# A change to a kernel

A Trainium2 kernel in raw Bass. Each change is traced through the code before it is run; then its result is given, and at the end why.

## The inputs

From the reference program:

~~~python
kernel_name = 'mk_xattn_seq_d2_seqx_r8_39a634'
~~~

The reference program's inputs, by name, type and shape:

~~~text
x: float32 [16, 64, 256]
ctx_2048: float32 [16, 64, 256]
mask_BxS2_bf1: bool [16, 64]
L0_xattn_w_qk: float32 [64, 64]
L0_xattn_w_v: float32 [64, 64]
L0_xattn_b_v: float32 [64]
L0_xattn_w_t: float32 [64, 64]
L0_xattn_b_t: float32 [64]
L1_xattn_ln1_w: float32 [256]
L1_xattn_ln1_b: float32 [256]
L1_xattn_q_w: float32 [256, 256]
L1_xattn_q_b: float32 [256]
L1_xattn_k_w: float32 [256, 256]
L1_xattn_k_b: float32 [256]
L1_xattn_v_w: float32 [256, 256]
L1_xattn_v_b: float32 [256]
L1_xattn_cproj_w: float32 [256, 256]
L1_xattn_cproj_b: float32 [256]
L1_xattn_ln2_w: float32 [256]
L1_xattn_ln2_b: float32 [256]
L1_xattn_fc_w: float32 [256, 1024]
L1_xattn_fc_b: float32 [1024]
L1_xattn_proj_w: float32 [1024, 256]
L1_xattn_proj_b: float32 [256]
~~~

## The kernel

This version passes the check below.

~~~python
from contextlib import ExitStack
import concourse.bass as bass
from concourse import mybir
F32 = mybir.dt.float32
F32R = mybir.dt.float32r
U8 = mybir.dt.uint8
ALU = mybir.AluOpType
ACT = mybir.ActivationFunctionType
AX = mybir.AxisListType
P = 128
BANK = 512
EXP_LN_SET = 6
FLOAT_MIN = -3.4028234663852886e38
LN_EPS = 1e-5
COLSUM_EPS = 1e-7
LN1_W, LN1_B, Q_B, K_B, V_B, LN2_W, LN2_B = range(0, 14, 2)
FC_B = 14
L0_BV, L0_BT = 22, 23
VEC_ROWS = 24
def xattn_two_layers(nc, A, out):
    B, C, D = A["x"].shape
    H = 16
    HD = D // H
    FF = A["L1_xattn_fc_w"].shape[1]
    N = B // 2
    HALVES = 2
    NH = N // HALVES
    TOK = NH * P
    G = D // P
    J = P // (2 * HD)
    HP = G * J
    M = FF // P
    SCALE = float(HD) ** -0.5
    W = 2 * BANK
    WPARTS = 2 * G * FF // W
    with ExitStack() as ctx:
        def sb(name, shape, dt=F32):
            return ctx.enter_context(nc.sbuf_tensor(name, shape, dt))
        def sem(name):
            return ctx.enter_context(nc.semaphore(name))
        wqk = sb("wqk", [P, C])
        wv0 = sb("wv0", [P, C])
        wt0 = sb("wt0", [P, C])
        gram = sb("gram", [P, P])
        wtT = sb("wtT", [P, P])
        wtvT = sb("wtvT", [P, P])
        bv_cols = sb("bv_cols", [P, P])
        wtbv = sb("wtbv", [P, P])
        ident = sb("ident", [P, P])
        ones = sb("ones", [P, P])
        vec0_rows = sb("vec0_rows", [VEC_ROWS - L0_BV, P])
        vec_rows = sb("vec_rows", [L0_BV, P])
        vec = sb("vec", [P, VEC_ROWS])
        parity = sb("parity", [P, 2])
        half_power = sb("half_power", [P, 1])
        wq = sb("wq", [P, G, D])
        wk = sb("wk", [P, G, D])
        wv = sb("wv", [P, G, D])
        wc = sb("wc", [P, G, D])
        wstage = sb("wstage", [P, W])
        wfc = [sb("wfc_hi", [P, G, FF], F32R), sb("wfc_lo", [P, G, FF], F32R)]
        wpj = [sb("wpj_hi", [P, M, D], F32R), sb("wpj_lo", [P, M, D], F32R)]
        cproj_b = sb("cproj_b", [P, D])
        proj_b = sb("proj_b", [P, D])
        mask8 = sb("mask8", [P, N, C], U8)
        maskadd = sb("maskadd", [P, N, C])
        rows = sb("rows", [P, N, D])
        ys = sb("ys", [P, N, D])
        ctxT = sb("ctxT", [P, G, TOK])
        keys = sb("keys", [P, G, 2, N * P])
        vals = sb("vals", [P, N, 2, HP, 2 * HD])
        gx = sb("gx", [P, 2, D])
        uext = sb("uext", [P, 2, 2, 3 * C])
        us = sb("us", [P, 2, 2, 2, P])
        att = sb("att", [P, 2, 2, 2, D])
        nmax = sb("nmax", [P, 2, 2, 2])
        rsum = sb("rsum", [P, 2, 2, 2])
        rinv = sb("rinv", [P, 2, 2, 2])
        csln = sb("csln", [P, D])
        csinv = sb("csinv", [P, D])
        mixn = sb("mixn", [P, D])
        rin = sb("rin", [P, 2, D])
        rout = sb("rout", [P, D])
        stats = sb("stats", [P, 6])
        mv = sb("mv", [P, 2, 2])
        vareps = sb("vareps", [P, 1])
        rstd = sb("rstd", [P, 1])
        xn = sb("xn", [P, 2, D])
        x1T = sb("x1T", [P, G, TOK])
        queries = sb("queries", [P, G, N * P])
        probs = sb("probs", [P, 2, G * BANK])
        smax = sb("smax", [P, H])
        psums = sb("psums", [P, 2, H])
        pinv = sb("pinv", [P, 2, H])
        prT = sb("prT", [P, HP, P])
        hdT = sb("hdT", [P, G, P])
        hn = sb("hn", [P, 2, D])
        hidf = sb("hidf", [P, G, P])
        hidT = [sb("hidT_hi", [P, G, N * P], F32R), sb("hidT_lo", [P, G, N * P], F32R)]
        act_ff = ys[:, 0:4, :].rearrange("p (k a) d -> p k (a d)", k=2)
        ff = [sb("ff_hi", [P, M, TOK], F32R), sb("ff_lo", [P, M, TOK], F32R)]
        psum = ctx.enter_context(nc.psum_tensor("psum", [P, 8, BANK], F32))
        PROJ0, ENERGY, MIX, WTX, TURN, FILL = 0, 1, 3, 5, 6, 7
        MLP_BANKS = [4, 5, 4, 5]
        SETUP_WT, SETUP_GRAM, SETUP_WTV, SETUP_VEC0, SETUP_WTBV, SETUP_VEC = 6, 5, 3, 4, 4, 6
        PROBST, HEADS = 4, 6
        wt_loaded, wqk_loaded, wv0_loaded = sem("wt_loaded"), sem("wqk_loaded"), sem("wv0_loaded")
        vec0_loaded, vec_loaded = sem("vec0_loaded"), sem("vec_loaded")
        x_loaded = [sem(f"x_loaded{i}") for i in range(3)]
        y_loaded = [sem(f"y_loaded{i}") for i in range(3)]
        w_loaded = {k: sem("w_loaded_" + k) for k in ("k", "v", "q", "c", "part", "cb", "pb", "mask")}
        diag_zeroed, ones_ready, ident_ready, zeros_ready = map(sem, ("diag_zeroed", "ones_ready", "ident_ready",
                                                                      "zeros_ready"))
        vec0_turned, vec0_ready, vec_turned, vec_ready, wt_turned, wt_ready = map(sem, (
            "vec0_turned", "vec0_ready", "vec_turned", "vec_ready", "wt_turned", "wt_ready"))
        bv_ready, gram_made, gram_ready, wtv_made, wtv_ready, wtbv_made, wtbv_ready = map(sem, (
            "bv_ready", "gram_made", "gram_ready", "wtv_made", "wtv_ready", "wtbv_made", "wtbv_ready"))
        mask_ready, parity_ready, stored = map(sem, ("mask_ready", "parity_ready", "stored"))
        S = {k: sem(k) for k in (
            "part_hi part_lo ctx_turned ctx_ready keys_made keys_ready values_made values_ready "
            "proj_made proj_ready energy_made energy_max energy_exp rowsum_inv scaled_u mixed wtx_made colsum_ln "
            "colsum_inv mix_normed relu_in relu_out x1_ready x1_stats x1_meanvar x1_vareps x1_rstd x1_normed x1_turned "
            "x1t_ready queries_made queries_ready x1_plus_bias scores_made scores_masked scores_max scores_shifted "
            "probs_exp probs_sum probs_inv probs_ready probs_turned probst_ready heads_made heads_ready attn_made "
            "hidden_ready hid_stats hid_meanvar hid_vareps hid_rstd hid_normed hid_turned hidf_ready hid_hi hid_lo "
            "hid_plus_bias fc_made gelu_ready ff_hi ff_lo mlp_made out_ready").split()}
        def wait(eng, name, count):
            if count > 0:
                eng.wait_ge(S[name], count)
        def bank(n):
            return psum[:, n, :]
        def halfbank(n, k):
            return psum[:, n, k * D:(k + 1) * D]
        def col(i):
            return vec[:, i:i + 1]
        def pairs(t, a, b):
            return t[2 * a:2 * b].rearrange("(n e) c m -> (e c) n m", e=2)
        LOADS = [(0, 1), (1, NH), (NH, N)]
        def landed(eng, sems, n):
            for (a, b), s in zip(LOADS, sems):
                if a <= n < b:
                    eng.wait_ge(s, 16)
        scores_ps = psum[:, 0:J, 0:G * P]
        probsT_ps = psum[:, PROBST:PROBST + 2, :].rearrange("p a (b t) -> p (a b) t", t=P)
        AT = N + 1
        STEPS = range(-1, AT + N + 3)
        UNITS = [(kind, h, i) for h in range(HALVES) for kind in ("ctx", "keys", "values") for i in range(2)]
        FILL_A = {-1: 0, 0: 1, 1: 3, 2: 5, 3: 6, 4: 8, 5: 9, 6: 10, 7: 11}
        FILL_B = {0: 2, 1: 4, 3: 7}
        QUERIES = {7: 0, 11: 1}
        WARM_UP = 6
        SPLIT = {1: 0, 2: 1, 4: 2, 6: 3}
        MLP = {AT + 7: [("fc", 0), ("fc", 1)], AT + 7.3: [("fc", 2), ("fc", 3)], AT + 8: [("fc", 4), ("fc", 5)],
               AT + 8.3: [("fc", 6), ("fc", 7)], AT + 9: [("pj", 0), ("pj", 1)], AT + 9.3: [],
               AT + 10: [("pj", 2), ("pj", 3)], AT + 10.3: []}
        def units(at, t):
            return [UNITS[at[t]]] if t in at else []
        block = ctx.enter_context(nc.Block())
        def load_vec(eng, layer, name, at, done):
            v = A[f"L{layer}_xattn_" + name]
            if layer == 0:
                dst = vec0_rows[at - L0_BV:at - L0_BV + 1, :].rearrange("r (e c) -> r e c", e=2)
                src = v.rearrange("(r o c) -> r o c", r=1, o=1).broadcast_to([1, 2, C])
            else:
                dst, src = vec_rows[at:at + v.shape[0] // P, :], v.rearrange("(r p) -> r p", p=P)
            eng.dma_start(dst, src).then_inc(done, 16)
        def load_twice(eng, name, w, done):
            src = A["L0_xattn_" + name].rearrange("(o c) m -> o c m", o=1).broadcast_to([2, C, C])
            eng.dma_start(w[:], src).then_inc(done, 16)
        def load_weight(eng, name, w, s):
            eng.dma_start(w[:], A["L1_xattn_" + name].rearrange("(g p) n -> p g n", p=P)).then_inc(w_loaded[s], 16)
        def load_pairs(eng, name, dst, sems, i):
            a, b = LOADS[i]
            eng.dma_start(dst[:, a:b, :], pairs(A[name], a, b)).then_inc(sems[i], 16)
        @block.sync
        def _(sp):
            load_twice(sp, "w_t", wt0, wt_loaded)
            load_twice(sp, "w_v", wv0, wv0_loaded)
            load_pairs(sp, "x", rows, x_loaded, 0)
            load_pairs(sp, "x", rows, x_loaded, 1)
            load_weight(sp, "k_w", wk, "k")
            for name, at in (("ln1_w", LN1_W), ("ln1_b", LN1_B), ("q_b", Q_B), ("k_b", K_B), ("v_b", V_B),
                             ("ln2_w", LN2_W), ("ln2_b", LN2_B), ("fc_b", FC_B)):
                load_vec(sp, 1, name, at, vec_loaded)
            load_weight(sp, "v_w", wv, "v")
            load_pairs(sp, "ctx_2048", ys, y_loaded, 2)
            load_pairs(sp, "x", rows, x_loaded, 2)
            load_weight(sp, "q_w", wq, "q")
            load_weight(sp, "cproj_w", wc, "c")
            fc = A["L1_xattn_fc_w"].rearrange("(g p) n -> g p n", p=P)
            pj = A["L1_xattn_proj_w"].rearrange("(a m p) n -> a p m n", p=P, m=W // D)
            for c in range(WPARTS):
                wait(sp, "part_lo", c)
                if c < G:
                    sp.dma_start(wstage[:], fc[c]).then_inc(w_loaded["part"], 16)
                else:
                    sp.dma_start(wstage[:].rearrange("p (m n) -> p m n", n=D), pj[c - G]
                                 ).then_inc(w_loaded["part"], 16)
            for n in range(N):
                wait(sp, "out_ready", n + 1)
                sp.dma_start(pairs(out, n, n + 1), rows[:, n:n + 1, :]).then_inc(stored, 16)
            sp.wait_ge(stored, N * 16)
        @block.gpsimd
        def _(pool):
            pool.memset(ones[:], 1.0).then_inc(ones_ready, 1)
            pool.wait_ge(ones_ready, 1)
            pool.affine_select(out=ident[:], in_=ones[:], compare_op=ALU.is_equal, fill=0.0, base=0,
                               pattern=[[-1, P]], channel_multiplier=1).then_inc(ident_ready, 1)
            load_vec(pool, 0, "b_v", L0_BV, vec0_loaded)
            load_vec(pool, 0, "b_t", L0_BT, vec0_loaded)
            pool.memset(half_power[:], -0.5).then_inc(zeros_ready, 1)
            pool.memset(uext[:], 1.0).then_inc(zeros_ready, 1)
            pool.memset(vals[:], 0.0).then_inc(zeros_ready, 1)
            for e in range(2):
                src = A["mask_BxS2_bf1"].rearrange("(n e) k -> e n k", e=2)[e:e + 1].broadcast_to([C, N, C])
                pool.dma_start(mask8[e * C:(e + 1) * C, :, :], src).then_inc(w_loaded["mask"], 16)
            pool.wait_ge(zeros_ready, 3)
            def inverse_std(name, n, meanvar):
                wait(pool, name + "_meanvar", n + 1)
                pool.tensor_scalar(vareps[:], meanvar[:, n % 2, 1:2], LN_EPS, 1.0, ALU.add,
                                   ALU.mult).then_inc(S[name + "_vareps"], 1)
                wait(pool, name + "_vareps", n + 1)
                pool.tensor_tensor(rstd[:], vareps[:], half_power[:], ALU.pow).then_inc(S[name + "_rstd"], 1)
                wait(pool, name + "_rstd", n + 1)
            for t in STEPS:
                n = t - 2
                if 0 <= n < N:
                    wait(pool, "relu_out", n + 1)
                    pool.tensor_tensor(rows[:, n, :], rows[:, n, :], rout[:], ALU.add).then_inc(S["x1_ready"], 1)
                n = t
                if 0 <= n < N:
                    for e in range(2):
                        wait(pool, "rowsum_inv", 2 * n + e + 1)
                        wait(pool, "mixed", 2 * (n - 2) + e + 1)
                        for j in range(2):
                            pool.tensor_scalar(us[:, n % 2, e, j, :], uext[:, n % 2, j, e * C:e * C + P],
                                               rinv[:, n % 2, e, j:j + 1], 1.0, ALU.mult,
                                               ALU.mult).then_inc(S["scaled_u"], 1)
                if t == 0:
                    for name, w, s in (("cproj_b", cproj_b, "cb"), ("proj_b", proj_b, "pb")):
                        src = A["L1_xattn_" + name].rearrange("(o d) -> o d", o=1).broadcast_to([P, D])
                        pool.dma_start(w[:], src).then_inc(w_loaded[s], 16)
                n = t - 2
                if 0 <= n < N:
                    inverse_std("x1", n, mv)
                    wait(pool, "x1_turned", n - 1)
                    pool.tensor_scalar(xn[:, n % 2, :], rows[:, n, :], mv[:, n % 2, 0:1], rstd[:, 0:1], ALU.subtract,
                                       ALU.mult).then_inc(S["x1_normed"], 1)
                    if n == 0:
                        pool.wait_ge(w_loaded["cb"], 16)
                        pool.wait_ge(w_loaded["pb"], 16)
                    wait(pool, "x1_normed", n + 1)
                    pool.tensor_tensor(rows[:, n, :], rows[:, n, :], cproj_b[:], ALU.add).then_inc(S["x1_plus_bias"], 1)
                if t in SPLIT:
                    c = SPLIT[t]
                    wait(pool, "part_hi", c + 1)
                    hi, lo = (wfc, wpj)[c // G]
                    k = c % G
                    hi, lo = (x[:, k, :] if c < G else x[:, k * (W // D):(k + 1) * (W // D), :] for x in (hi, lo))
                    src = wstage[:] if c < G else wstage[:].rearrange("p (m n) -> p m n", n=D)
                    pool.tensor_tensor(lo, src, hi.bitcast(F32), ALU.subtract).then_inc(S["part_lo"], 1)
                n = t - AT - 2
                if 0 <= n < N:
                    inverse_std("hid", n, mv)
                    wait(pool, "hid_turned", n - 1)
                    pool.tensor_scalar(hn[:, n % 2, :], rows[:, n, :], mv[:, n % 2, 0:1], rstd[:, 0:1], ALU.subtract,
                                       ALU.mult).then_inc(S["hid_normed"], 1)
                    wait(pool, "hid_normed", n + 1)
                    pool.tensor_tensor(rows[:, n, :], rows[:, n, :], proj_b[:], ALU.add).then_inc(S["hid_plus_bias"], 1)
                n = t - AT - 3
                if 0 <= n < N:
                    wait(pool, "hid_hi", n + 1)
                    cols = slice(n * P, (n + 1) * P)
                    pool.tensor_tensor(hidT[1][:, :, cols], hidf[:], hidT[0][:, :, cols].bitcast(F32),
                                       ALU.subtract).then_inc(S["hid_lo"], 1)
                n = t - AT + 1
                if 0 <= n < N:
                    wait(pool, "probs_inv", n + 1)
                    heads = probs[:, n % 2, :].rearrange("p (h k) -> p h k", h=H)
                    pool.tensor_tensor(heads, heads, pinv[:, n % 2, :].unsqueeze(2).broadcast_to([P, H, C]),
                                       ALU.mult).then_inc(S["probs_ready"], 1)
        def gelu(act, h, unit):
            k = M * h + unit[1]
            wait(act, "fc_made", k + 1)
            wait(act, "ff_lo", k - 1)
            act.activation(act_ff[:, k % 2, :], bank(k % 4), ACT.Gelu_apprx_tanh,
                           bias=col(FC_B + unit[1])).then_inc(S["gelu_ready"], 1)
        @block.scalar
        def _(act):
            load_twice(act, "w_qk", wqk, wqk_loaded)
            load_pairs(act, "ctx_2048", ys, y_loaded, 0)
            load_pairs(act, "ctx_2048", ys, y_loaded, 1)
            def identity(dst, src, bias, scale, done):
                act.activation(dst, src, ACT.Identity, bias=bias, scale=scale).then_inc(S[done], 1)
            def fill(unit):
                kind, h, i = unit
                if kind == "ctx":
                    wait(act, "ctx_turned", 2 * h + i + 1)
                    wait(act, "values_made", 2 * h)
                    act.copy(ctxT[:, :, 2 * i * P:2 * (i + 1) * P].rearrange("p g (a t) -> p a g t", a=2),
                             bank(FILL).rearrange("p (a g t) -> p a g t", a=2, g=G)).then_inc(S["ctx_ready"], 1)
                if kind == "values":
                    wait(act, "values_made", 2 * h + i + 1)
                    if h == i == 0:
                        act.wait_ge(zeros_ready, 3)
                    for a in range(2):
                        n = NH * h + 2 * i + a
                        for e in range(2):
                            src = psum[e * C:(e + 1) * C, FILL, a * D:(a + 1) * D].rearrange(
                                "p (i b d) -> p i b d", b=2, d=HD)
                            for b in range(2):
                                act.copy(vals[b * C:(b + 1) * C, n, e, :, b * HD:(b + 1) * HD],
                                         src[:, :, b, :]).then_inc(S["values_ready"], 1)
            def energy_exp(n, e):
                wait(act, "energy_max", 2 * n + e + 1)
                wait(act, "mixed", 2 * (n - 2) + e + 1)
                for j in range(2):
                    act.activation(att[:, n % 2, e, j, :], halfbank(ENERGY + e, j), ACT.Exp,
                                   bias=nmax[:, n % 2, e, j:j + 1],
                                   accum_out=rsum[:, n % 2, e, j:j + 1]).then_inc(S["energy_exp"], 1)
            act.add_instruction(mybir.InstLoadActFuncSet(name=nc.get_next_instruction_name(),
                                                         act_func_set_id=EXP_LN_SET, ins=[], outs=[]))
            for t in STEPS:
                if 0 <= t < N:
                    energy_exp(t, 0)
                n = t - 2
                if 0 <= n < N:
                    wait(act, "relu_in", n + 1)
                    wait(act, "x1_ready", n)
                    if n == 0:
                        act.wait_ge(vec0_ready, 1)
                    act.activation(rout[:], rin[:, n % 2, :], ACT.Relu, bias=col(L0_BT)).then_inc(S["relu_out"], 1)
                if 0 <= t < N:
                    energy_exp(t, 1)
                for u in units(FILL_A, t):
                    fill(u)
                n = t - 1
                if 0 <= n < N:
                    wait(act, "wtx_made", n + 1)
                    for e in range(2):
                        act.activation(csln[e * C:(e + 1) * C, :],
                                       psum[(1 - e) * C:(2 - e) * C, MIX + n % 2, e * D:(e + 1) * D], ACT.Ln,
                                       bias=COLSUM_EPS).then_inc(S["colsum_ln"], 1)
                    wait(act, "colsum_ln", 2 * n + 2)
                    wait(act, "mix_normed", 2 * n)
                    act.activation(csinv[:], csln[:], ACT.Exp, scale=-1.0).then_inc(S["colsum_inv"], 1)
                for u in units(FILL_B, t):
                    fill(u)
                if t in QUERIES:
                    for g in range(G):
                        wait(act, "queries_made", G * QUERIES[t] + g + 1)
                        identity(queries[:, g, QUERIES[t] * TOK:(QUERIES[t] + 1) * TOK], bank(FILL), col(Q_B + g), 1.0,
                                 "queries_ready")
                n = t - 3
                if 0 <= n < N:
                    wait(act, "x1_turned", n + 1)
                    wait(act, "queries_made", G * (n // NH))
                    if n == 0:
                        act.wait_ge(vec_ready, 1)
                    for g in range(G):
                        identity(x1T[:, g, (n % NH) * P:(n % NH + 1) * P], psum[:, TURN, g * P:(g + 1) * P],
                                 col(LN1_B + g), col(LN1_W + g), "x1t_ready")
                n = t - AT - 3
                if 0 <= n < N:
                    wait(act, "hid_turned", n + 1)
                    wait(act, "hid_lo", n)
                    for g in range(G):
                        identity(hidf[:, g, :], psum[:, FILL, g * P:(g + 1) * P], col(LN2_B + g), col(LN2_W + g),
                                 "hidf_ready")
                for u in MLP.get(t, []):
                    gelu(act, 0, u) if u[0] == "fc" else None
                n = t - AT - 1
                if 0 <= n < N:
                    wait(act, "heads_made", n + 1)
                    for g in range(G):
                        identity(hdT[:, g, :], psum[:, HEADS, g * P:(g + 1) * P], col(V_B + g), 1.0, "heads_ready")
                for u in MLP.get(t + 0.3, []):
                    gelu(act, 0, u) if u[0] == "fc" else None
                n = t - AT + 1
                if 0 <= n < N:
                    wait(act, "scores_shifted", n + 1)
                    act.activation(probs[:, n % 2, :], probs[:, n % 2, :], ACT.Exp,
                                   scale=SCALE).then_inc(S["probs_exp"], 1)
                n = t - AT
                if 0 <= n < N:
                    wait(act, "probs_turned", n + 1)
                    act.copy(prT[:, 0:HP // 2, :].rearrange("p a t -> p (a t)"), bank(PROBST)
                             ).then_inc(S["probst_ready"], 1)
            for m in range(M):
                gelu(act, 1, ("fc", m))
        @block.vector
        def _(dve):
            for w in (wtT, gram, wtvT):
                ins = dve.memset(w[:], 0.0)
            ins.then_inc(diag_zeroed, 1)
            dve.wait_ge(ident_ready, 1)
            dve.tensor_reduce(parity[:], ident[:].rearrange("p (j a d) -> p a j d", a=2, d=HD), AX.XY,
                              ALU.add).then_inc(parity_ready, 1)
            dve.wait_ge(diag_zeroed, 1)
            def diagonal(dst, b, done):
                for e in range(2):
                    r = slice(e * C, (e + 1) * C)
                    dve.tensor_copy(dst[r, r], psum[r, b, 0:C]).then_inc(done, 1)
            dve.wait_ge(wt_turned, 1)
            diagonal(wtT, SETUP_WT, wt_ready)
            dve.wait_ge(gram_made, 1)
            diagonal(gram, SETUP_GRAM, gram_ready)
            dve.wait_ge(vec0_turned, 1)
            dve.tensor_copy(vec[:, L0_BV:VEC_ROWS], psum[:, SETUP_VEC0, 0:VEC_ROWS - L0_BV]).then_inc(vec0_ready, 1)
            dve.wait_ge(wtv_made, 1)
            diagonal(wtvT, SETUP_WTV, wtv_ready)
            dve.wait_ge(vec0_ready, 1)
            dve.tensor_scalar(bv_cols[:], ones[:], col(L0_BV), None, ALU.mult).then_inc(bv_ready, 1)
            def fill(unit):
                kind, h, g = unit
                if kind == "keys":
                    if h == g == 0:
                        dve.wait_ge(parity_ready, 1)
                        dve.wait_ge(vec_turned, 1)
                        dve.tensor_copy(vec[:, 0:L0_BV], psum[:, SETUP_VEC, 0:L0_BV]).then_inc(vec_ready, 1)
                        dve.wait_ge(vec_ready, 1)
                    wait(dve, "keys_made", 2 * h + g + 1)
                    for a in range(2):
                        dve.tensor_scalar(keys[:, g, a, h * TOK:(h + 1) * TOK], bank(FILL), col(K_B + g),
                                          parity[:, a:a + 1], ALU.add, ALU.mult).then_inc(S["keys_ready"], 1)
            def mean_var(name, n):
                dve.bn_stats(stats[:], rows[:, n, :]).then_inc(S[name + "_stats"], 1)
                wait(dve, name + "_stats", n + 1)
                dve.bn_aggr(mv[:, n % 2, :], stats[:]).then_inc(S[name + "_meanvar"], 1)
            def split_ff(h, m):
                k = M * h + m
                wait(dve, "gelu_ready", k + 1)
                wait(dve, "mlp_made", NH * h)
                dve.tensor_copy(ff[0][:, m, :], act_ff[:, k % 2, :]).then_inc(S["ff_hi"], 1)
                wait(dve, "ff_hi", k + 1)
                dve.tensor_tensor(ff[1][:, m, :], act_ff[:, k % 2, :], ff[0][:, m, :].bitcast(F32),
                                  ALU.subtract).then_inc(S["ff_lo"], 1)
            def result(h, i):
                n = NH * h + i
                wait(dve, "mlp_made", n + 1)
                wait(dve, "hid_plus_bias", n + 1)
                dve.tensor_tensor(rows[:, n, :], halfbank(MLP_BANKS[i], 0), rows[:, n, :],
                                  ALU.add).then_inc(S["out_ready"], 1)
            def mlp_unit(h, unit):
                (split_ff if unit[0] == "fc" else result)(h, unit[1])
            for t in STEPS:
                n = t
                if 0 <= n < N:
                    for e in range(2):
                        wait(dve, "energy_made", 2 * n + e + 1)
                        wait(dve, "energy_exp", 2 * (2 * (n - 2) + e + 1))
                        dve.tensor_reduce(nmax[:, n % 2, e, :], bank(ENERGY + e).rearrange("p (j m) -> p j m", j=2),
                                          AX.X, ALU.max, negate=True).then_inc(S["energy_max"], 1)
                n = t + 1
                if 0 <= n < N:
                    wait(dve, "proj_made", n + 1)
                    dve.tensor_copy(gx[:, n % 2, :], halfbank(PROJ0, 0)).then_inc(S["proj_ready"], 1)
                    wait(dve, "scaled_u", 4 * (n - 1))
                    if n == 0:
                        dve.wait_ge(wtbv_made, 1)
                        dve.tensor_copy(wtbv[:], psum[:, SETUP_WTBV, 0:P]).then_inc(wtbv_ready, 1)
                        dve.wait_ge(wtbv_ready, 1)
                        dve.wait_ge(zeros_ready, 3)
                    dst = uext[:, n % 2, :, :].rearrange("p j (b c) -> p j b c", b=3)[:, :, 0:3:2, :]
                    dve.tensor_tensor(dst, halfbank(PROJ0, 1).rearrange("p (j b c) -> p j b c", j=2, b=2),
                                      wtbv[:].rearrange("p (b c) -> p b c", b=2).unsqueeze(1)
                                      .broadcast_to([P, 2, 2, C]), ALU.add).then_inc(S["proj_ready"], 1)
                n = t
                if 0 <= n < N:
                    for e in range(2):
                        wait(dve, "energy_exp", 2 * (2 * n + e + 1))
                        wait(dve, "scaled_u", 4 * (n - 1))
                        dve.reciprocal(rinv[:, n % 2, e, :], rsum[:, n % 2, e, :]).then_inc(S["rowsum_inv"], 1)
                for u in units(FILL_A, t):
                    fill(u)
                n = t - 2
                if 0 <= n < N:
                    wait(dve, "x1_ready", n + 1)
                    mean_var("x1", n)
                if t in SPLIT:
                    c = SPLIT[t]
                    dve.wait_ge(w_loaded["part"], 16 * (c + 1))
                    k = c % G
                    hi = wfc[0][:, k, :] if c < G else wpj[0][:, k * (W // D):(k + 1) * (W // D), :]
                    src = wstage[:] if c < G else wstage[:].rearrange("p (m n) -> p m n", n=D)
                    dve.tensor_copy(hi, src).then_inc(S["part_hi"], 1)
                for u in units(FILL_B, t):
                    fill(u)
                if t == 5:
                    dve.wait_ge(w_loaded["mask"], 32)
                    dve.tensor_scalar(maskadd[:], mask8[:], -1.0, -FLOAT_MIN, ALU.add,
                                      ALU.mult).then_inc(mask_ready, 1)
                n = t - 1
                if 0 <= n < N:
                    wait(dve, "colsum_inv", n + 1)
                    for e in range(2):
                        dve.tensor_tensor(mixn[e * C:(e + 1) * C, :],
                                          psum[e * C:(e + 1) * C, MIX + n % 2, e * D:(e + 1) * D],
                                          csinv[e * C:(e + 1) * C, :], ALU.mult).then_inc(S["mix_normed"], 1)
                    wait(dve, "mix_normed", 2 * n + 2)
                    wait(dve, "relu_out", n - 1)
                    dve.tensor_tensor(rin[:, n % 2, :], halfbank(WTX, 0), mixn[:],
                                      ALU.subtract).then_inc(S["relu_in"], 1)
                n = t - AT - 2
                if 0 <= n < N:
                    wait(dve, "attn_made", n + 1)
                    wait(dve, "x1_plus_bias", n + 1)
                    dve.tensor_tensor(rows[:, n, :], halfbank(HEADS, 0), rows[:, n, :],
                                      ALU.add).then_inc(S["hidden_ready"], 1)
                    wait(dve, "hidden_ready", n + 1)
                    mean_var("hid", n)
                n = t - AT - 3
                if 0 <= n < N:
                    wait(dve, "hidf_ready", 2 * n + 2)
                    dve.tensor_copy(hidT[0][:, :, n * P:(n + 1) * P], hidf[:]).then_inc(S["hid_hi"], 1)
                for u in MLP.get(t, []):
                    mlp_unit(0, u)
                n = t - AT + 1
                s = n % 2
                if 0 <= n < N:
                    def heads():
                        return probs[:, s, :].rearrange("p (h k) -> p h k", h=H)
                    wait(dve, "scores_made", n + 1)
                    if n == 0:
                        dve.wait_ge(mask_ready, 1)
                    wait(dve, "probs_turned", n - 1)
                    dve.tensor_tensor(probs[:, s, :].rearrange("p (j i k) -> p j i k", j=J, k=C),
                                      scores_ps.rearrange("p j (i k) -> p j i k", k=C),
                                      maskadd[:, n:n + 1, :].unsqueeze(1).broadcast_to([P, J, H // J, C]),
                                      ALU.add).then_inc(S["scores_masked"], 1)
                    wait(dve, "scores_masked", n + 1)
                    dve.tensor_reduce(smax[:], heads(), AX.X, ALU.max).then_inc(S["scores_max"], 1)
                    wait(dve, "scores_max", n + 1)
                    dve.tensor_tensor(heads(), heads(), smax[:].unsqueeze(2).broadcast_to([P, H, C]),
                                      ALU.subtract).then_inc(S["scores_shifted"], 1)
                    wait(dve, "probs_exp", n + 1)
                    dve.tensor_reduce(psums[:, s, :], heads(), AX.X, ALU.add).then_inc(S["probs_sum"], 1)
                    wait(dve, "probs_sum", n + 1)
                    wait(dve, "probs_ready", n - 1)
                    dve.reciprocal(pinv[:, s, :], psums[:, s, :]).then_inc(S["probs_inv"], 1)
                for u in MLP.get(t + 0.3, []):
                    mlp_unit(0, u)
                n = t - AT
                if 0 <= n < N:
                    wait(dve, "probs_turned", n + 1)
                    dve.tensor_copy(prT[:, HP // 2:HP, :].rearrange("p a t -> p (a t)"), bank(PROBST + 1)
                                    ).then_inc(S["probst_ready"], 1)
            for m in range(M):
                mlp_unit(1, ("fc", m))
            for i in range(NH):
                mlp_unit(1, ("pj", i))
        @block.tensor
        def _(pe):
            def mm(dst, lhsT, rhs, start=True, stop=True):
                return pe.matmul(dst, lhsT, rhs, start=start, stop=stop)
            pe.wait_ge(ones_ready, 1)
            for _ in range(WARM_UP):
                mm(psum[:, ENERGY, 0:P], ones[:], ones[:])
            pe.wait_ge(ident_ready, 1)
            pe.wait_ge(wt_loaded, 16)
            for r in (slice(0, C), slice(C, P)):
                ins = mm(psum[r, SETUP_WT, 0:C], wt0[r, :], ident[r, r])
            ins.then_inc(wt_turned, 1)
            pe.wait_ge(wqk_loaded, 16)
            for r in (slice(0, C), slice(C, P)):
                ins = mm(psum[r, SETUP_GRAM, 0:C], wqk[r, :], wqk[r, :])
            ins.then_inc(gram_made, 1)
            pe.wait_ge(vec0_loaded, 2 * 16)
            pe.transpose(psum[:, SETUP_VEC0, 0:VEC_ROWS - L0_BV], vec0_rows[:],
                         ident[0:VEC_ROWS - L0_BV, 0:VEC_ROWS - L0_BV]).then_inc(vec0_turned, 1)
            pe.wait_ge(wv0_loaded, 16)
            pe.wait_ge(wt_ready, 2)
            for r in (slice(0, C), slice(C, P)):
                ins = mm(psum[r, SETUP_WTV, 0:C], wv0[r, :], wtT[r, r])
            ins.then_inc(wtv_made, 1)
            def free_fill(i):
                if i > 0:
                    kind, h, k = UNITS[i - 1]
                    wait(pe, *{"ctx": ("ctx_ready", 2 * h + k + 1), "keys": ("keys_ready", 2 * (2 * h + k + 1)),
                               "values": ("values_ready", 8 * (2 * h + k + 1))}[kind])
            def fill(i):
                kind, h, k = UNITS[i]
                free_fill(i)
                if kind == "ctx":
                    for a in range(2):
                        n = NH * h + 2 * k + a
                        landed(pe, y_loaded, n)
                        for g in range(G):
                            ins = pe.transpose(psum[:, FILL, a * D + g * P:a * D + (g + 1) * P],
                                               ys[:, n, g * P:(g + 1) * P], ident[:])
                    ins.then_inc(S["ctx_turned"], 1)
                if kind == "keys":
                    pe.wait_ge(w_loaded["k"], 16)
                    wait(pe, "ctx_ready", 2 * (h + 1))
                    for c in range(G):
                        ins = mm(bank(FILL), wk[:, c, k * P:(k + 1) * P], ctxT[:, c, :], c == 0, c == G - 1)
                    ins.then_inc(S["keys_made"], 1)
                if kind == "values":
                    pe.wait_ge(w_loaded["v"], 16)
                    for a in range(2):
                        tok = slice((2 * k + a) * P, (2 * k + a + 1) * P)
                        for c in range(G):
                            ins = mm(halfbank(FILL, a), ctxT[:, c, tok], wv[:, c, :], c == 0, c == G - 1)
                    ins.then_inc(S["values_made"], 1)
            def mlp_unit(h, unit):
                kind, i = unit
                if kind == "fc":
                    k = M * h + i
                    if k < 4:
                        wait(pe, "scores_masked", N)
                    wait(pe, "gelu_ready", k - 3)
                    wait(pe, "hid_lo", NH * (h + 1))
                    if k == 0:
                        wait(pe, "part_lo", WPARTS)
                    for c in range(G):
                        for a, b in ((0, 0), (0, 1), (1, 0)):
                            ins = mm(bank(k % 4), wfc[a][:, c, i * P:(i + 1) * P],
                                     hidT[b][:, c, h * TOK:(h + 1) * TOK], c == 0 and a + b == 0,
                                     c == G - 1 and (a, b) == (1, 0))
                    ins.then_inc(S["fc_made"], 1)
                else:
                    b0 = MLP_BANKS[i]
                    wait(pe, "probst_ready", 2 * N)
                    wait(pe, "out_ready", NH * h + i - 1)
                    for m in range(M):
                        if i == 0:
                            wait(pe, "ff_lo", M * h + m + 1)
                        for a, b in ((0, 0), (0, 1), (1, 0)):
                            ins = mm(halfbank(b0, 0), ff[a][:, m, i * P:(i + 1) * P], wpj[b][:, m, :],
                                     m == 0 and a + b == 0, m == M - 1 and (a, b) == (1, 0))
                    ins.then_inc(S["mlp_made"], 1)
            for t in STEPS:
                n = t
                if 0 <= n < N:
                    for e in range(2):
                        wait(pe, "proj_ready", 2 * n + 1)
                        wait(pe, "energy_exp", 2 * (2 * (n - 1) + e + 1))
                        landed(pe, y_loaded, n)
                        r = slice(e * C, (e + 1) * C)
                        for j in range(2):
                            ins = mm(halfbank(ENERGY + e, j), ys[r, n, j * P:(j + 1) * P], gx[r, n % 2, :])
                        ins.then_inc(S["energy_made"], 1)
                n = t + 1
                if 0 <= n < N:
                    if n == 0:
                        pe.wait_ge(gram_ready, 2)
                    landed(pe, x_loaded, n)
                    wait(pe, "proj_ready", 2 * n)
                    mm(halfbank(PROJ0, 0), gram[:], rows[:, n, :])
                    if n == 0:
                        pe.wait_ge(wtv_ready, 2)
                    for j in range(2):
                        ins = mm(psum[:, PROJ0, D + j * P:D + (j + 1) * P], rows[:, n, j * P:(j + 1) * P], wtvT[:])
                    ins.then_inc(S["proj_made"], 1)
                    if n == 0:
                        pe.wait_ge(bv_ready, 1)
                        mm(psum[:, SETUP_WTBV, 0:P], bv_cols[:], wtT[:]).then_inc(wtbv_made, 1)
                if t == 0:
                    pe.wait_ge(vec_loaded, 8 * 16)
                    pe.transpose(psum[:, SETUP_VEC, 0:L0_BV], vec_rows[:],
                                 ident[0:L0_BV, 0:L0_BV]).then_inc(vec_turned, 1)
                if t in FILL_A:
                    fill(FILL_A[t])
                n = t - 1
                if 0 <= n < N:
                    for e in range(2):
                        wait(pe, "scaled_u", 2 * (2 * n + e + 1))
                        wait(pe, "mix_normed", 2 * (n - 1))
                        for j in range(2):
                            ins = mm(halfbank(MIX + n % 2, e), us[:, n % 2, e, j, :], att[:, n % 2, e, j, :], j == 0,
                                     j == 1)
                        ins.then_inc(S["mixed"], 1)
                    wait(pe, "relu_in", n)
                    mm(halfbank(WTX, 0), wtT[:], rows[:, n, :]).then_inc(S["wtx_made"], 1)
                if t in FILL_B:
                    fill(FILL_B[t])
                n = t - 3
                if 0 <= n < N:
                    wait(pe, "x1_normed", n + 1)
                    wait(pe, "x1t_ready", 2 * n)
                    for g in range(G):
                        ins = pe.transpose(psum[:, TURN, g * P:(g + 1) * P], xn[:, n % 2, g * P:(g + 1) * P], ident[:])
                    ins.then_inc(S["x1_turned"], 1)
                if t in QUERIES:
                    h = QUERIES[t]
                    if h == 0:
                        pe.wait_ge(w_loaded["q"], 16)
                    wait(pe, "values_ready", 8 * 4)
                    wait(pe, "x1t_ready", 2 * NH * (h + 1))
                    for g in range(G):
                        wait(pe, "queries_ready", G * h + g)
                        for c in range(G):
                            ins = mm(bank(FILL), wq[:, c, g * P:(g + 1) * P], x1T[:, c, :], c == 0, c == G - 1)
                        ins.then_inc(S["queries_made"], 1)
                n = t - AT - 3
                if 0 <= n < N:
                    wait(pe, "hid_normed", n + 1)
                    wait(pe, "queries_ready", 2 * G)
                    wait(pe, "hidf_ready", 2 * n)
                    for g in range(G):
                        ins = pe.transpose(psum[:, FILL, g * P:(g + 1) * P], hn[:, n % 2, g * P:(g + 1) * P], ident[:])
                    ins.then_inc(S["hid_turned"], 1)
                n = t - AT + 1
                if 0 <= n < N:
                    if n == 0:
                        wait(pe, "energy_exp", 4 * N)
                        wait(pe, "mix_normed", 2 * (N - 1))
                    wait(pe, "queries_ready", G * (n // NH + 1))
                    wait(pe, "keys_ready", 4 * (n // NH + 1))
                    wait(pe, "scores_masked", n)
                    for g in range(G):
                        for e in range(2):
                            k = slice(n * P + e * C, n * P + (e + 1) * C)
                            for j in range(J):
                                r = slice(32 * j, 32 * (j + 1))
                                ins = mm(scores_ps[e * C:(e + 1) * C, j, g * P:(g + 1) * P], queries[r, g, k],
                                         keys[r, g, :, k])
                    ins.then_inc(S["scores_made"], 1)
                for u in MLP.get(t, []):
                    mlp_unit(0, u)
                n = t - AT - 1
                if 0 <= n < N:
                    wait(pe, "probst_ready", 2 * (n + 1))
                    wait(pe, "values_ready", 8 * 4)
                    wait(pe, "x1t_ready", 2 * N)
                    wait(pe, "hidden_ready", n)
                    for e in range(2):
                        for g in range(G):
                            for j in range(J):
                                ins = mm(psum[32 * j:32 * (j + 1), HEADS, g * P + e * C:g * P + (e + 1) * C],
                                         vals[:, n, e, g * J + j, :], prT[:, j * G + g, e * C:(e + 1) * C])
                    ins.then_inc(S["heads_made"], 1)
                for u in MLP.get(t + 0.3, []):
                    mlp_unit(0, u)
                n = t - AT
                if 0 <= n < N:
                    if n == 0:
                        wait(pe, "relu_in", N)
                    wait(pe, "probs_ready", n + 1)
                    wait(pe, "probst_ready", 2 * n)
                    for i in range(HP):
                        ins = pe.transpose(probsT_ps[:, i, :], probs[:, n % 2, i * P:(i + 1) * P], ident[:])
                    ins.then_inc(S["probs_turned"], 1)
                n = t - AT - 1
                if 0 <= n < N:
                    if n == 0:
                        pe.wait_ge(w_loaded["c"], 16)
                    wait(pe, "heads_ready", 2 * (n + 1))
                    for c in range(G):
                        ins = mm(halfbank(HEADS, 0), hdT[:, c, :], wc[:, c, :], c == 0, c == G - 1)
                    ins.then_inc(S["attn_made"], 1)
            for m in range(M):
                mlp_unit(1, ("fc", m))
            for i in range(NH):
                mlp_unit(1, ("pj", i))
_OUT = ((16, 64, 256), "float32")
def kernel(**inputs):
    import numpy as _np
    import concourse.bacc as _bacc
    from concourse import mybir as _mybir
    from concourse.bass_utils import run_bass_kernel_spmd as _run
    nc = _bacc.Bacc("TRN2", target_bir_lowering=False, num_devices=1)
    arrays, aps = {}, {}
    for name, a in inputs.items():
        a = _np.ascontiguousarray(a)
        if a.dtype == _np.bool_:
            a = a.view(_np.uint8)
        arrays[f"in_{name}_dram"] = a
        aps[name] = nc.dram_tensor(f"in_{name}_dram", a.shape, _mybir.dt.from_np(a.dtype), kind="ExternalInput").ap()
    out = nc.dram_tensor("out_0_dram", _OUT[0], _mybir.dt.from_np(_np.dtype(_OUT[1])), kind="ExternalOutput").ap()
    xattn_two_layers(nc, aps, out)
    r = _run(nc, [arrays], core_ids=[0])
    return r.results[0]["out_0_dram"]
~~~

## The check

Each version is built for the chip and then run in the instruction-level simulator with its race detector on. The run must end, and the outputs must be finite and agree with the reference within bounds. A version can fail by a data race, a semaphore race, a deadlock, NaN or inf, wrong values, a read of memory that it has not written, or a refusal by the build. The simulator fills memory that was never written with NaN and refuses most reads of bytes that still belong to an earlier tile.

## Change 1, to the kernel above

~~~diff
--- before.py
+++ after.py
@@ -52,6 +52,7 @@
         vec_rows = sb("vec_rows", [L0_BV, P])
         vec = sb("vec", [P, VEC_ROWS])
         parity = sb("parity", [P, 2])
+        keys_b = sb("keys_b", [P, G, 2])
         half_power = sb("half_power", [P, 1])
         wq = sb("wq", [P, G, D])
         wk = sb("wk", [P, G, D])
@@ -115,7 +116,8 @@
             "vec0_turned", "vec0_ready", "vec_turned", "vec_ready", "wt_turned", "wt_ready"))
         bv_ready, gram_made, gram_ready, wtv_made, wtv_ready, wtbv_made, wtbv_ready = map(sem, (
             "bv_ready", "gram_made", "gram_ready", "wtv_made", "wtv_ready", "wtbv_made", "wtbv_ready"))
-        mask_ready, parity_ready, stored = map(sem, ("mask_ready", "parity_ready", "stored"))
+        mask_ready, parity_ready, keys_b_ready, stored = map(sem, ("mask_ready", "parity_ready", "keys_b_ready",
+                                                                   "stored"))
         S = {k: sem(k) for k in (
             "part_hi part_lo ctx_turned ctx_ready keys_made keys_ready values_made values_ready "
             "proj_made proj_ready energy_made energy_max energy_exp rowsum_inv scaled_u mixed wtx_made colsum_ln "
@@ -145,8 +147,8 @@
         AT = N + 1
         STEPS = range(-1, AT + N + 3)
         UNITS = [(kind, h, i) for h in range(HALVES) for kind in ("ctx", "keys", "values") for i in range(2)]
-        FILL_A = {-1: 0, 0: 1, 1: 3, 2: 5, 3: 6, 4: 8, 5: 9, 6: 10, 7: 11}
-        FILL_B = {0: 2, 1: 4, 3: 7}
+        FILL_A = {-1: 0, 0: 1, 1: 3, 2: 5, 4: 6, 6: 7, 8: 8, 9: 9, 10: 10, 11: 11}
+        FILL_B = {0: 2, 1: 4}
         QUERIES = {7: 0, 11: 1}
         WARM_UP = 6
         SPLIT = {1: 0, 2: 1, 4: 2, 6: 3}
@@ -299,6 +301,13 @@
                     wait(act, "values_made", 2 * h)
                     act.copy(ctxT[:, :, 2 * i * P:2 * (i + 1) * P].rearrange("p g (a t) -> p a g t", a=2),
                              bank(FILL).rearrange("p (a g t) -> p a g t", a=2, g=G)).then_inc(S["ctx_ready"], 1)
+                if kind == "keys":
+                    wait(act, "keys_made", 2 * h + i + 1)
+                    if h == i == 0:
+                        act.wait_ge(keys_b_ready, G)
+                    for a in range(2):
+                        identity(keys[:, i, a, h * TOK:(h + 1) * TOK], bank(FILL), keys_b[:, i, a:a + 1],
+                                 parity[:, a:a + 1], "keys_ready")
                 if kind == "values":
                     wait(act, "values_made", 2 * h + i + 1)
                     if h == i == 0:
@@ -376,16 +385,16 @@
                         identity(hdT[:, g, :], psum[:, HEADS, g * P:(g + 1) * P], col(V_B + g), 1.0, "heads_ready")
                 for u in MLP.get(t + 0.3, []):
                     gelu(act, 0, u) if u[0] == "fc" else None
+                n = t - AT
+                if 0 <= n < N:
+                    wait(act, "probs_turned", n + 1)
+                    act.copy(prT[:, 0:HP // 2, :].rearrange("p a t -> p (a t)"), bank(PROBST)
+                             ).then_inc(S["probst_ready"], 1)
                 n = t - AT + 1
                 if 0 <= n < N:
                     wait(act, "scores_shifted", n + 1)
                     act.activation(probs[:, n % 2, :], probs[:, n % 2, :], ACT.Exp,
                                    scale=SCALE).then_inc(S["probs_exp"], 1)
-                n = t - AT
-                if 0 <= n < N:
-                    wait(act, "probs_turned", n + 1)
-                    act.copy(prT[:, 0:HP // 2, :].rearrange("p a t -> p (a t)"), bank(PROBST)
-                             ).then_inc(S["probst_ready"], 1)
             for m in range(M):
                 gelu(act, 1, ("fc", m))
         @block.vector
@@ -411,18 +420,6 @@
             diagonal(wtvT, SETUP_WTV, wtv_ready)
             dve.wait_ge(vec0_ready, 1)
             dve.tensor_scalar(bv_cols[:], ones[:], col(L0_BV), None, ALU.mult).then_inc(bv_ready, 1)
-            def fill(unit):
-                kind, h, g = unit
-                if kind == "keys":
-                    if h == g == 0:
-                        dve.wait_ge(parity_ready, 1)
-                        dve.wait_ge(vec_turned, 1)
-                        dve.tensor_copy(vec[:, 0:L0_BV], psum[:, SETUP_VEC, 0:L0_BV]).then_inc(vec_ready, 1)
-                        dve.wait_ge(vec_ready, 1)
-                    wait(dve, "keys_made", 2 * h + g + 1)
-                    for a in range(2):
-                        dve.tensor_scalar(keys[:, g, a, h * TOK:(h + 1) * TOK], bank(FILL), col(K_B + g),
-                                          parity[:, a:a + 1], ALU.add, ALU.mult).then_inc(S["keys_ready"], 1)
             def mean_var(name, n):
                 dve.bn_stats(stats[:], rows[:, n, :]).then_inc(S[name + "_stats"], 1)
                 wait(dve, name + "_stats", n + 1)
@@ -471,8 +468,14 @@
                         wait(dve, "energy_exp", 2 * (2 * n + e + 1))
                         wait(dve, "scaled_u", 4 * (n - 1))
                         dve.reciprocal(rinv[:, n % 2, e, :], rsum[:, n % 2, e, :]).then_inc(S["rowsum_inv"], 1)
-                for u in units(FILL_A, t):
-                    fill(u)
+                if t == 0:
+                    dve.wait_ge(vec_turned, 1)
+                    dve.tensor_copy(vec[:, 0:L0_BV], psum[:, SETUP_VEC, 0:L0_BV]).then_inc(vec_ready, 1)
+                    dve.wait_ge(parity_ready, 1)
+                    dve.wait_ge(vec_ready, 1)
+                    for g in range(G):
+                        dve.tensor_scalar(keys_b[:, g, :], parity[:], col(K_B + g), None,
+                                          ALU.mult).then_inc(keys_b_ready, 1)
                 n = t - 2
                 if 0 <= n < N:
                     wait(dve, "x1_ready", n + 1)
@@ -484,8 +487,6 @@
                     hi = wfc[0][:, k, :] if c < G else wpj[0][:, k * (W // D):(k + 1) * (W // D), :]
                     src = wstage[:] if c < G else wstage[:].rearrange("p (m n) -> p m n", n=D)
                     dve.tensor_copy(hi, src).then_inc(S["part_hi"], 1)
-                for u in units(FILL_B, t):
-                    fill(u)
                 if t == 5:
                     dve.wait_ge(w_loaded["mask"], 32)
                     dve.tensor_scalar(maskadd[:], mask8[:], -1.0, -FLOAT_MIN, ALU.add,
@@ -515,6 +516,11 @@
                     dve.tensor_copy(hidT[0][:, :, n * P:(n + 1) * P], hidf[:]).then_inc(S["hid_hi"], 1)
                 for u in MLP.get(t, []):
                     mlp_unit(0, u)
+                def second_half_of_turned_probs(n):
+                    if 0 <= n < N:
+                        wait(dve, "probs_turned", n + 1)
+                        dve.tensor_copy(prT[:, HP // 2:HP, :].rearrange("p a t -> p (a t)"), bank(PROBST + 1)
+                                        ).then_inc(S["probst_ready"], 1)
                 n = t - AT + 1
                 s = n % 2
                 if 0 <= n < N:
@@ -533,18 +539,16 @@
                     wait(dve, "scores_max", n + 1)
                     dve.tensor_tensor(heads(), heads(), smax[:].unsqueeze(2).broadcast_to([P, H, C]),
                                       ALU.subtract).then_inc(S["scores_shifted"], 1)
+                    second_half_of_turned_probs(n - 1)
                     wait(dve, "probs_exp", n + 1)
                     dve.tensor_reduce(psums[:, s, :], heads(), AX.X, ALU.add).then_inc(S["probs_sum"], 1)
                     wait(dve, "probs_sum", n + 1)
                     wait(dve, "probs_ready", n - 1)
                     dve.reciprocal(pinv[:, s, :], psums[:, s, :]).then_inc(S["probs_inv"], 1)
+                if n == N:
+                    second_half_of_turned_probs(n - 1)
                 for u in MLP.get(t + 0.3, []):
                     mlp_unit(0, u)
-                n = t - AT
-                if 0 <= n < N:
-                    wait(dve, "probs_turned", n + 1)
-                    dve.tensor_copy(prT[:, HP // 2:HP, :].rearrange("p a t -> p (a t)"), bank(PROBST + 1)
-                                    ).then_inc(S["probst_ready"], 1)
             for m in range(M):
                 mlp_unit(1, ("fc", m))
             for i in range(NH):
~~~

### Trace

1. The hunks, in order.
 a. Adds the SBUF tensor `keys_b` [P, G, 2], 16 bytes a partition.
 b. Adds the semaphore `keys_b_ready`.
 c. Rewrites `FILL_A` and `FILL_B`, the step at which each FILL (bank 7) unit runs. `QUERIES` stays as a context line.
 d. ACT `fill` gains a "keys" branch reading bank 7, `keys_b`, `parity`, and writing `keys`.
 e. On ACT the `prT` first-half copy (bank 4) moves ahead of the probs `Exp`.
 f. DVE loses `fill`, with its waits on `parity_ready`, `vec_turned`, `vec_ready`, `keys_made`.
 g. DVE gains a `t == 0` block: the `vec` copy from bank 6 and the two `keys_b` products.
 h. The DVE second `fill` call site goes.
 i. The DVE second-half `prT` copy (bank 5) becomes a function, called between `scores_shifted` and the `probs_exp` wait, and once at `n == N`.
 The PE block has no hunk.

2. Constants. B=16, D=256, C=64 give N=8, NH=4, G=2, J=4, HP=8, AT=9, and steps -1 to 19. `UNITS` is 0,1 ctx; 2,3 keys; 4,5 values for h=0; 6,7 ctx; 8,9 keys; 10,11 values for h=1. Every unit still appears once, in rising order: -1:0, 0:1 and 2, 1:3 and 4, 2:5, 4:6, 6:7, 8:8, 9:9, 10:10, 11:11.

3. Is `keys_b` written before ACT reads it? DVE at t=0 waits `vec_turned`, copies `vec`, waits `parity_ready` and `vec_ready`, then issues two `tensor_scalar` instructions with `keys_b_ready` increments. ACT waits `keys_b_ready` >= G = 2 at its first keys unit. Both increments come from DVE, and no other increment reaches that semaphore. The wait also covers `parity`, whose completion DVE had waited for. The bytes are ready when read.

4. Could DVE and ACT block each other at t=0? ACT reaches keys unit 2 in `FILL_B` after both `energy_exp` calls and the ctx copy of unit 1. The DVE block needs `vec_turned`, which PE issues at t=0 before `fill(FILL_A[0])`. DVE's earlier wait, `energy_exp` for `rowsum_inv`, is met by ACT work placed before the fill. So t=0 finishes.

5. Arithmetic and operands. The old form was (k + b) * parity; the new one is Identity(parity * k + b * parity), the same value. Scale and bias are [P, 1] SBUF operands, the kind `identity` takes for `x1T`, and the Trainium skill's ScalarE activation-tables page says each may be a per-partition pointer operand, with SBUF or PSUM operands. Bank 7 is read by ACT for all units now; PE overwrites it after `free_fill`'s wait on the previous unit. For unit 3 that wait is `keys_ready` >= 2, which two ACT writes supply. Legal and ordered.

6. The removed DVE waits: was bank 6 (`SETUP_VEC`, later `TURN`) protected by them? PE writes `TURN` first at t=3. By then PE has passed `free_fill(3)`, needing `keys_ready` >= 2, which ACT gives only after `keys_b_ready`, which follows `vec_ready`. The copy out of bank 6 has therefore completed.

7. Now the new schedule on PE. At t=4, unit 6: `free_fill` waits `values_ready` >= 8 * (0 + 1 + 1) = 16; units 4 and 5 give 8 each, as the ACT loop is 2 (a) x 2 (e) x 2 (b). Met. ACT waits `values_made` >= 2 before rewriting `ctxT`; met. At t=6, unit 7 waits `ctx_ready` >= 3; met. Steps up to 6 do not stall on bank 7.

8. At t=7, `t in QUERIES` holds with h=0. PE issues:
 `wait(pe, "values_ready", 8 * 4)`
 so it needs 32. The only increments of `values_ready` are in ACT's values branch, 8 per unit, over units 4, 5, 10 and 11. Under the old table unit 11 was at t=7 (`7: 11`), and `fill` for t=7 stands earlier in the PE loop than the queries, so 32 could be reached. Under the new table `10: 10, 11: 11` put the last two units at t=10 and t=11. At t=7 the count can reach only 16.

9. Might ACT produce the missing 16 without PE? Its values branch first waits `wait(act, "values_made", 2 * h + i + 1)`, that is 3 and 4 for units 10 and 11. `values_made` is raised to 3 and 4 only by PE matmuls in `fill(10)` and `fill(11)`, which lie later in the same PE program, behind the blocked wait. Does the diff rewrite that wait? None of its hunks reaches the tensor block. PE waits on ACT, ACT on PE instructions that cannot be fetched past the wait: a cycle that no timing breaks.

10. Is t=7 reached at all? x1 turning for n=4 precedes the queries there and needs `x1_normed` >= 5 and `x1t_ready` >= 8, from earlier steps of Pool and ACT. ACT itself at t=7 would next stop at `queries_made` >= 1, after finishing earlier work. Nothing in steps 1 to 6 depends on t=7, so PE arrives and stops.

11. The same mistake recurs later: at t=10 PE's heads for n=0 wait `values_ready` >= 32 while unit 11 is at t=11. That point is behind the first stall.

12. The `prT` moves. At t=9 DVE runs scores for n=1, then `second_half_of_turned_probs(0)`, waiting `probs_turned` >= 1; PE issues scores for n=1 before the n=0 transposes, so that wait alone can be met. ACT's copy before `Exp` waits on the same transposes and precedes DVE's wait for `probs_exp`. The last call is at t=16, n == 8, copying n=7. These form no cycle of their own.

13. Weighing. No unordered access or illegal operand turned up before t=7. The forecast is that PE stops at t=7 on `values_ready` 32 with at most 16 available, on every schedule. The other engines then starve, and the kernel never ends.

Verdict before the run: it deadlocks (chance of passing: 2 in 100).

### Result

The version deadlocked.

~~~text
DeadlockException: Deadlock detected!
simulate(): machine quiescent with 14 timeline(s) still parked — deadlock:
  Core 0: ACT waits for PE, PE waits for ACT.
  Core 0: ACT is stuck at I-542 (Activation, kernel.py:296): queries_made (Sem170) is 0 and must be >= 1. PE I-1530 (Matmult, kernel.py:559) would add 1, but comes 2 instructions after I-1528, where PE is stuck; 3 more instructions would add to it.
  Core 0: PE is stuck at I-1528 (EventSemaphore, just before kernel.py:559): values_ready (Sem147) is 16 and must be >= 32. ACT I-582 (TensorCopy, kernel.py:321) wo
~~~

## Trying a fix

Step 8 found it: PE I-1528 holds 16 of 32 `values_ready`; ACT I-542 therefore sees `queries_made` 0. Step 11's heads wait needs the same cut. Queries now sit between units 7 and 8, so bank 7 also needs `ctx_ready` 4 before and `queries_ready` 2 after.

~~~diff
--- before.py
+++ after.py
@@ -597,4 +597,5 @@
                     pe.wait_ge(w_loaded["k"], 16)
                     wait(pe, "ctx_ready", 2 * (h + 1))
+                    wait(pe, "queries_ready", G * h)
                     for c in range(G):
                         ins = mm(bank(FILL), wk[:, c, k * P:(k + 1) * P], ctxT[:, c, :], c == 0, c == G - 1)
@@ -690,5 +691,5 @@
                     if h == 0:
                         pe.wait_ge(w_loaded["q"], 16)
-                    wait(pe, "values_ready", 8 * 4)
+                    free_fill(8 + 4 * h)
                     wait(pe, "x1t_ready", 2 * NH * (h + 1))
                     for g in range(G):
@@ -726,5 +727,5 @@
                 if 0 <= n < N:
                     wait(pe, "probst_ready", 2 * (n + 1))
-                    wait(pe, "values_ready", 8 * 4)
+                    wait(pe, "values_ready", 16 * (n // NH + 1))
                     wait(pe, "x1t_ready", 2 * N)
                     wait(pe, "hidden_ready", n)
~~~

`free_fill` asks for `ctx_ready` 4 at t=7 and `values_ready` 32 at t=11, both already issued. Unit 8 waits for both query reads, which ACT issues at t=7. Heads 0 to 3 need 16 values, heads 4 to 7 need 32 from t=14. The remaining risk is the moved `prT` copies, which the stall hid; at t=16 their order holds when recounted. Chance of passing: 90 in 100.

The patched version passed the check.

The run confirms that the deadlock is gone and that the three hunks pass together, not that each is needed alone; the patched version was not run on a chip. The patch cures the fault and keeps the new schedule. The heads wait is slightly coarser than needed: by the `vals` that unit 4 writes, heads 0 and 1 need only 8 of `values_ready`, and heads 4 and 5 only 24.

## Why change 1 failed

The rule comes from the code: a wait must not need increments that depend on later instructions of the same in-order program. Before the change `7: 11` put the last unit's fill ahead of the t=7 queries, so the wait for all of `values_ready` could be met there.

The same placement also protected bank 7: with every unit done before the first queries, no unit wrote the bank after them. Once units 8 to 11 follow, the second rule applies: the next writer of a bank has to wait for the reads of its latest contents, here the queries copies, and not only for those of the previous unit.

A chip would hang too (not run); the Trainium skill's hang page lists unsatisfiable semaphore waits as a cause.

The trace in hindsight. Steps 8 and 9 decided it, and step 10's prediction of where ACT stops is confirmed as well. Step 5 is false in one point, that bank 7 is ordered by the wait on the previous unit: unit 8 at t=8 writes the bank after the t=7 queries, and `free_fill(8)` asks only `ctx_ready` >= 4, so nothing made it wait for ACT's last queries copy. The stall masked that fault (not run alone), and the added `queries_ready` wait removes it. Step 11's second fault, the heads wait at t=10, was masked too (not run alone). By the code it is real, 24 reachable against 32, and the patched version removes it by asking 16 for heads 0 to 3. The passing run shows no fault in the simulator from the moved `prT` copies of step 12 or the `keys_b` path of steps 3 to 6, apart from step 5's bank 7 point; the patch edits neither.

To carry over. When a schedule table moves producers to later steps, recompute at each consumer step how far every semaphore it waits on can have risen, including waits in blocks that the diff leaves alone, and check who now writes a shared bank after each reader.
